# A change to a kernel

A Trainium2 kernel in Tile for eight cores. Each change is traced through the code before it is run; then its result is given, and at the end why.

## The inputs

From the reference program:

~~~python
kernel_name = 'mk_xattn_seq_d2_seqx_r4_4d7997'
~~~

The reference program's inputs, by name, type and shape, before any split over the cores:

~~~text
x: bfloat16 [64, 128, 256]
ctx_1024: bfloat16 [64, 128, 256]
L0_xattn_ln_q_g: bfloat16 [256]
L0_xattn_ln_q_b: bfloat16 [256]
L0_xattn_ln_k_g: bfloat16 [256]
L0_xattn_ln_k_b: bfloat16 [256]
L0_xattn_ln_v_g: bfloat16 [256]
L0_xattn_ln_v_b: bfloat16 [256]
L0_xattn_Wq: bfloat16 [16, 64, 256]
L0_xattn_Wk: bfloat16 [16, 64, 256]
L0_xattn_Wv: bfloat16 [16, 64, 256]
L0_xattn_fc_w: bfloat16 [256, 1024]
L0_xattn_fc_b: bfloat16 [256]
L0_xattn_rel_bias: bfloat16 [1023]
L0_xattn_ln2_g: bfloat16 [256]
L0_xattn_ln2_b: bfloat16 [256]
L0_xattn_W1: bfloat16 [1024, 256]
L0_xattn_b1: bfloat16 [1024]
L0_xattn_W2: bfloat16 [256, 1024]
L0_xattn_b2: bfloat16 [256]
L1_xattn_Wq: bfloat16 [256, 256]
L1_xattn_bq: bfloat16 [256]
L1_xattn_Wk: bfloat16 [256, 16]
L1_xattn_bk: bfloat16 [16]
L1_xattn_Wv: bfloat16 [256, 16]
L1_xattn_bv: bfloat16 [16]
L1_xattn_Wo: bfloat16 [256, 256]
L1_xattn_bo: bfloat16 [256]
L1_xattn_Wg: bfloat16 [512, 256]
L1_xattn_bg: bfloat16 [256]
L1_xattn_rms_w: bfloat16 [256]
~~~

## The kernel

This version passes the check below. Parts that the changes do not touch are left out, as marked.

~~~python
import concourse.bass as bass
from concourse import mybir
from concourse.masks import make_identity
from contextlib import ExitStack
BF = mybir.dt.bfloat16
F32 = mybir.dt.float32
AF = mybir.ActivationFunctionType
OP = mybir.AluOpType
AX = mybir.AxisListType
NB = 8
D = 256
SHIFT0 = 30.0
SHIFT1 = 30.0
RL_LO = 2.0 ** -100
RL_HI = 2.0 ** 70
PREFIX0 = "L0_xattn_"
PREFIX1 = "L1_xattn_"
X_LAST = 7
F_PRIO = (9.5, 11.0)
L1_PRIO = 12.0
L1_STEP = 0.5
Y_FIRST = 0
LAT = 0.18
EVAC_V = 0.3
SAME = 0.10
TABLE_LOAD = 1.28
def input_shard_spec():
    cores = ("core_a", "core_b", "hbm")
    return {"x": (cores, None, None), "ctx_1024": (cores, None, None)}
def dram_ap(t, offset, ap):
    return bass.AP(t, offset, ap)
def bcast_mid(ap, n):
    return ap.unsqueeze(1).to_broadcast([ap.shape[0], n, ap.shape[1]])
def bcast_last(ap, n):
    return ap.unsqueeze(2).to_broadcast([ap.shape[0], ap.shape[1], n])
PRIOS = (
    -1643, 301, -481, -225, -77, -4, -471, -682, -331, -306, 318, 36, 110, 104, -604, 59, -37, 11, -521, -385, -452,
    -74, 295, -38, -1054, -148, -1091, -51, 452, 203, -558, -538, -581, -255, -598, -431, -164, -1112, -829, -175,
    -350, -502, -586, -540, -718, -578, -709, -358, 199, -193, -340, 360, -438, 35, 1042, 35, 1389, -131, 1090, -19,
    740, -307, 821, -477, 1123, -102, 1216, -232, 1224, -51, 1318, 86, 1434, 24, 1415, -6, 1336, 114, 1025, -486,
    1292, -49, 1406, 115, 1487, 81, 761, 74, 743, 82, 548, 88, 762, -211, 582, -199, 569, -77, 440, -96, 747, -437,
    -677, -301, -394, -665, -562, -1200, -546, -554, -528, -658, -703, -340, -418, -245, -327, -43, 279, -416, -67,
    338, 2, -51, 1418, -69, 1319, -55, 1437, -39, 1454, -230, 1411, -74, 1246, -44, 1072, -85, 1139, -21, 1316, -22,
    1358, -30, 1364, -50, 1277, -46, 1338, -54, 1334, -28, 1378, -11, 1275, -65, 626, -60, 948, -77, 950, -66, 825,
    -90, 912, -118, 940, -147, 597, -158, 783, 493, -353, 194, -965, -67, -922, 100, -539, 261, -37, 57, -1212, -15,
    -902, 50, -817, 47, -1251, -775, 36, -106, -264, -216, -406, -522, -472, -462, -449, -810, -526, -402, -687,
    -462, 109, -315, -179, -547, -857, -45, -575, 279, -453, -274, 695, 33, -121, -201, 51, -111, -319, -64, 153,
    -475, -3, 228, -663, 130, 103, -471, -109, -495, -731, -239, -764, 402, -99, 300, 796, -29, 121, -485, 28, 150,
    -341, 0, -218, -518, -70, -82, -683, -188, -266, -684, -500, -651, -997, -269, -1350, 361, -649, -335, 618, 38,
    -82, -319, -16, -86, -468, -59, -277, -469, -54, -114, -478, -55, -94, -501, -267, -453, -987, -117, -1302, 473,
    -886, -623, 564, 88, -104, -37, 30, -432, 16, 44, 89, -395, -76, 30, -356, 70, 64, -335, -115, -364, -856, -136,
    -699, 198, -106, -803, 828, 128, -380, 240, 70, 202, 205, 41, 135, -293, 52, 89, -265, 89, -44, -464, -373,
    -472, -727, -72, -1053, 68, -834, -795, 623, -113, -72, -324, 76, -30, -146, 62, -14, -322, 20, -58, -769, 15,
    -74, -532, -468, -788, -721, 163, -647, 273, -828, -337, 688, 129, 425, 408, 371, 468, 134, 127, -77, -135,
    -188, -241, -225, 444, 350, -48, 15, -630, -454, 206, -146, 52, -252, -224, 978, -543, -434, 68, -14, 100, -498,
    -371, -43, 474, -18, 752, -205, 206, -253, 397, 578, 360, 849, 598, 771, 129, 937, 176, 71, 107, 228, -19, 280,
    -32, 631, -193, -1001, -257, -1219, -585, -991, -976, -1306, -712, -1008, -1555, -1824, -1229, -171, -377, -448,
    -874, -946, -238, -270, -142, 650, 688, 508, 242, 665, 164, 443, 365, 984, 468, 668, 421, 719, 186, 716, 252,
    -11, 418, -69, 511, -576, 414, -281, -77, -1287, -1114, -1087, -993, 507, -346, 515, 1029, -219, -724, 118,
    -350, -343, -716, 248, -336, -517, -359, -149, 108, -555, -115, -551, -887, -801, -1074, 80, 328, 37, -21, 151,
    1035, 64, 728, -123, -697, 116, 29, 350, 396, 531, 195, 50, 281, 575, 293, -26, 295, -86, -325, -238, -544, 249,
    399, -248, -292, 126, 1177, 250, 672, -84, -741, -95, -296, -107, 170, 458, -555, -356, -91, 289, 143, -364,
    -92, -500, -817, -579, -1099, 78, -310, -561, -1005, 307, 1008, 612, 893, -50, -603, -367, -352, -514, -170,
    -42, -778, -813, -629, -279, -268, -705, -214, -662, -1033, -842, -1517, -2, -124, -569, -295, 73, 938, 172,
    879, 167, -635, -183, 561, -282, -360, 622, -236, -24, 265, 284, 620, 103, 642, 31, -681, -882, -1200, -157,
    254, -97, -416, 111, 623, 235, 979, 211, -751, -252, -9, 431, 132, 973, 160, 229, 230, 182, 739, -48, 986, -67,
    -333, -417, -87, 462, 240, -354, -181, 584, 765, 355, 1206, 586, -547, 99, 122, 282, 263, 669, 510, 439, 654,
    1012, 1046, 394, 1214, 150, 75, 74, 252, 729, 649, -93, -200, 248, 1171, 814, 1296, 357, -462, 334, 168, 233,
    -20, 356, 270, 382, 425, 901, 649, -157, 659, 280, -171, -153, -408, 971, 1074, 540, 487, 316, 1654, 718, 1044,
    1034, 401, 347, 459, -23, 291, -127, 37, 1133, -1511)
PENS = (
    102, 149, 121, 10, 3, 7, -81, -112, -73, 15, -260, -166, -18, -140, -238, -89, 144, -421, 104, -1, 292, 295,
    197, 139, 210, 57, -11, 428, 158, -7, 90, 262, 125, 36, -13, -13, -13, 268, 212, -7, -111, -120, -3, 166, 34,
    162, -38, 61, 39, 142, 36, 170, 142, 8, -65, -24, -65, -94, -99, -184, 23, -61, -48, -98, -60, -89, -95, -124,
    -103, -71, -27, -71, -125, -58, 52, 9, -39, 38, 41, -61, -33, -52, 8, -41, -46, -80, -30, 51, 94, 95, 115, 53,
    128, -18, 95, 56, 164, 100, 139, 115, 139, 272, 286, 84, 59, 58, 110, 210, 326, 81, 33, 68, 14, 208, 257, 242,
    158, 121, 145, 305, 119, 157, 339, 66, 124, 67, 47, 95, 75, 4, 50, 2, 25, -123, -61, -155, -81, -115, -100,
    -198, -180, -246, -232, -261, -210, -214, -79, -204, -175, -166, -137, -163, -119, -148, -148, -116, -161, -207,
    -166, -195, -108, -208, -106, -97, 8, -66, -131, -235, -135, -88, 37, -252, -157, -463, -148, -217, -93, -27,
    -54, 84, -53, -455, 27, -395, -18, -46, 40, 21, 24, 109, 124, -15, -162, -213, -103, -204, -188, -262, -378,
    -281, -237, -283, -150, -178, -250, -81, -195, -140, -218, -190, -212, -54, -52, -7, -46, 83, -76, -156, 1,
    -112, -53, -123, -246, -23, -119, -178, 26, 84, 29, 113, 94, 119, 16, 47, -87, 169, 142, 65, 98, 213, 17, -121,
    72, -128, -52, 11, 54, 214, 154, 106, 253, 215, 130, 244, 220, 176, 158, 251, 134, 216, 285, 330, 289, 265, 232,
    197, 397, 260, 234, 235, 224, 267, 185, 99, 177, 122, 10, 103, 154, 306, 60, 65, -72, 107, -32, 16, -19, 89, 5,
    6, 178, -4, 81, 49, -2, 72, 49, 5, 117, 62, -6, -11, 160, 31, -82, -170, -86, -69, -14, -26, -2, 86, -80, -35,
    75, -105, -78, -153, -161, -56, -6, -154, -6, 39, -31, 5, 77, 108, -77, -151, -79, -113, -11, -95, -90, -4,
    -102, -119, -4, -90, -141, -45, -38, -13, -108, -113, -30, -79, -156, -50, -118, 39, -134, -127, -9, -54, 50,
    -75, 131, 234, 73, 102, 185, 92, -35, 2, -81, -22, -48, 9, 189, 282, 71, 91, 75, 163, 53, 123, 76, 22, 74, -3,
    132, 301, 67, -175, -111, -201, -192, 387, 8, -307, -140, -344, -91, -267, -14, -309, 116, -199, 40, -247, 40,
    -161, -17, -153, -68, -119, -4, -155, -41, -243, -63, -274, -180, -203, -274, -124, -255, -167, -204, -118,
    -264, -149, -343, -69, -187, -26, -204, -88, -14, -257, -37, -76, 40, -145, -37, -253, 40, -135, -12, -23, 114,
    -72, 195, 49, 246, -34, 258, -57, 34, 225, 149, 103, 81, 159, 42, 70, -122, 175, -146, 94, -4, 129, -137, 27,
    -44, -113, -37, -41, -80, -74, -44, -227, 40, -77, 16, 136, -120, -103, 104, 93, 23, 128, 175, 163, 51, -15,
    376, 515, 72, -31, -241, 137, 146, 95, 136, 140, 244, -16, 243, 32, 42, 55, -192, -42, 111, -91, -46, 113, 168,
    122, -71, -130, 106, 311, -183, -201, -370, -70, -32, -65, -51, -116, 21, -200, 60, -87, 13, 77, -199, 45, 17,
    -68, -55, 81, 171, 59, 6, -46, 160, 426, 94, 180, -121, 185, 148, -18, 23, -26, 52, -283, 22, -122, -33, 28,
    -27, -20, 125, -102, -16, 90, 88, -12, -67, -264, 71, 317, -84, -72, -340, -29, 73, 2, 25, -16, 85, -345, -91,
    -102, 6, 51, -118, -60, 32, -179, -116, 127, -59, 54, -117, -107, -62, 216, -160, -284, -429, -115, -76, -109,
    -68, -42, -144, -501, -211, -135, 41, 163, -56, -20, 52, 5, 75, 239, 186, 113, -30, 27, 95, 355, 1, -142, -302,
    3, 97, 168, 220, 148, 102, -59, 190, 90, 221, 343, 116, 154, 246, 140, 73, 186, 99, 129, 22, 55, 273, 431, 84,
    -33, -181, 4, 193, 234, 264, 296, 250, -31, 188, 138, 189, 117, -109, -80, 91, 86, 40, 212, 103, 42, -163, -129,
    66, 173, -77, -367, -553, -117, -152, -137, -67, -175, 126, -355, -280, -579)
class Buf:
    def __init__(self, pool, shape, dtype, name, tag=None, bufs=1):
        self.args = (pool, shape, dtype, name, tag or name, bufs)
        self.tag, self.bufs = (id(pool), tag or name), bufs
        self.users, self.t = [], None
    def alloc(self):
        pool, shape, dtype, name, tag, bufs = self.args
        self.t = pool.tile(shape, dtype, name=name, tag=tag, bufs=bufs)
    def __getitem__(self, ix):
        return self.t[ix]
class Op:
    __slots__ = ("alts", "prio", "phase", "deps", "nsucc", "bufs", "eng", "end", "order", "table", "slack", "succ", "left", "gate", "idle", "rt")
class Plan:
    def __init__(self):
        self.ops, self.writers, self.phase = [], {}, 0
    def have(self, token, at):
        o = Op()
        o.alts, o.prio, o.phase, o.deps, o.bufs = [], 0, 0, [], []
        o.eng, o.end, o.order, o.table, o.slack = "DMA", at, -1, None, 0
        self.writers.setdefault(token, []).append(o)
    def add(self, alts, r=(), w=(), prio=0.0, table=None, slack=0.0, phase=None, gate=None):
        o = Op()
        o.gate = gate
        o.alts, o.prio, o.table, o.phase, o.slack = alts, prio, table, phase, slack
        o.deps = []
        for t in r:
            assert t in self.writers, t
            o.deps += [d for d in self.writers[t] if d not in o.deps]
        for t in w:
            self.writers.setdefault(t, []).append(o)
        o.bufs = []
        for t in list(r) + list(w):
            b = t[0] if isinstance(t, tuple) else t
            if isinstance(b, Buf) and b not in o.bufs:
                o.bufs.append(b)
                b.users.append(o)
        o.eng = o.end = o.order = None
        self.ops.append(o)
        return o
    def tune(self, prios, pens):
        for o, p, q in zip(self.ops, prios, pens):
            o.prio += p / 100
            o.alts = o.alts[:1] + [(*a[:3], (a[3] if len(a) > 3 else 0.0) + q / 100) for a in o.alts[1:]]
    def schedule(self):
        free, table = {}, [None]
        live = {}
        for o in self.ops:
            o.succ, o.left = [], 0
        for o in self.ops:
            for d in o.deps:
                if d.order is None:
                    d.succ.append(o)
                    o.left += 1
        ready = []
        def make_ready(o):
            o.rt = {}
            for alt in o.alts:
                eng = alt[0]
                o.rt[eng] = max([d.end + (SAME if d.eng == eng else LAT) for d in o.deps], default=0.0)
            ready.append(o)
        for o in self.ops:
            if o.left == 0:
                make_ready(o)
        phased = [o for o in self.ops if o.phase is not None]
        n, order = 0, []
        allocated = set()
        while n < len(self.ops):
            phased = [o for o in phased if o.order is None]
            cur = min((o.phase for o in phased), default=None)
            waiting = min((o.phase for o in phased if o.left), default=99)
            cands = []
            for o in ready:
                if o.gate is not None and o.gate > waiting:
                    continue
                if o.phase is not None and o.phase != cur:
                    continue
                at, ok, new = 0.0, True, {}
                for b in o.bufs:
                    if id(b) in allocated:
                        continue
                    lst = live.get(b.tag, ())
                    ahead = new.get(b.tag, 0)
                    new[b.tag] = ahead + 1
                    if len(lst) + ahead >= b.bufs:
                        for u in lst[ahead - b.bufs].users:
                            if u.order is None:
                                ok = False
                                break
                            at = max(at, u.end + LAT)
                    if not ok:
                        break
                if not ok:
                    continue
                best = None
                for alt in o.alts:
                    eng, cost = alt[0], alt[1]
                    st = max(at, o.rt[eng], free.get(eng, 0.0))
                    c = cost
                    if eng == "S" and o.table is not None and table[0] is not None and o.table != table[0]:
                        c = cost + TABLE_LOAD
                    key = st + c + (alt[3] if len(alt) > 3 else 0.0)
                    if best is None or key < best[0]:
                        best = (key, st, st + c, eng, alt)
                cands.append((best[1], o.prio, best, o, at))
            assert cands, "no instruction can be issued"
            lo = min(c[0] for c in cands)
            pick = min((c for c in cands if c[0] <= lo + 0.02), key=lambda c: (c[1], c[0]))
            eng = pick[2][3]
            for c in cands:
                if c[2][3] == eng and c[1] < pick[1] - 0.25 and c[0] < pick[0] + 0.15:
                    pick = c
            st, _, best, o, _ = pick
            for b in o.bufs:
# ... lines 216 to 232 left out
    def emit(self, warm):
        for o, alt in self.order:
            for b in o.bufs:
                if b.t is None:
                    b.alloc()
            if o.idle >= 0.25 and o.bufs and o.bufs[-1].tag[1] in ("mm", "sc"):
                warm(o.bufs[-1].t, o.idle - 0.12)
            alt[2]()
def forward(tc, ins, out, ok_out, safe):
# ... lines 242 to 244 left out
    V, S, G, PE = nc.vector, nc.scalar, nc.gpsimd, nc.tensor
# ... lines 246 to 252 left out
    ):
        P = Plan()
        def mm():
            return Buf(pp, [128, 512], F32, "mm", "mm", 4)
        def mmb():
            return Buf(pp, [128, 1024], BF, "mmb", "mm", 4)
        def sc():
            return Buf(pp, [128, 2, 4, 128], F32, "sc", "sc", 2)
        def cbuf(shape, name, dtype=BF, tag=None):
            return Buf(cp, shape, dtype, name, tag)
        def wbuf(shape, name, dtype=BF, tag=None):
            return Buf(wp, shape, dtype, name, tag)
        def rbuf(shape, name, dtype=BF, bufs=3):
            return Buf(rp, shape, dtype, name, None, bufs)
        ident = cp.tile([128, 128], BF, name="ident")
        make_identity(nc, ident[:])
        nhalf = cp.tile([128, 8], F32, name="nhalf")
        G.memset(nhalf[:], -0.5)
        P.have("ident", 0.5)
        busy = cp.tile([128, 512], BF, name="busy")
        V.memset(busy[:], 1.0)
        def warm(t, us):
            if safe:
                return
            if t.shape[1] == 1024:
                for i in range(int(us / 0.07)):
                    PE.transpose(t[:, (i % 8) * 128:(i % 8 + 1) * 128], ident[:], ident[:])
                return
            dst = t[:, 0, :, :].rearrange("p a b -> p (a b)") if len(t.shape) == 4 else t[:]
            for _ in range(int(us / 0.135)):
                PE.matmul(dst[:, 0:256], lhsT=ident[:], rhs=busy[:, 0:256], start=True, stop=True)
        def ld(eng, shape, src, name, at, tag=None):
            b = Buf(cp, shape, BF, name, tag)
            b.alloc()
            eng.dma_start(out=b.t[:], in_=src)
            P.have(b, at)
            return b
        xs = cp.tile([128, NB, D], BF, name="xs")
        cs = cp.tile([128, NB, D], BF, name="cs")
# ... lines 292 to 294 left out
        def load_vecs(eng, specs, name, at):
            n = sum(k for _, _, k in specs)
            rows = Buf(cp, [n, 128], BF, name + "_r")
            rows.alloc()
            cols = cbuf([128, n], name, F32)
            r = 0
            for vn, src, k in specs:
                eng.dma_start(out=rows.t[r:r + k, :], in_=src.rearrange("(k p) -> k p", p=128))
                vec_at[vn] = (cols, r)
                r += k
            P.have(rows, at)
            return rows, cols, n
        def vec(name, k):
            cols, r = vec_at[name]
            return cols.t[:, r + k:r + k + 1]
        def nat(src2d, name, tag, at):
            if not safe:
                b = Buf(cp, [128, 2, 1024], BF, name + "T", "T" + name)
                b.alloc()
                for k in range(2):
                    nc.sync.dma_start_transpose(out=b.t[:, k, :], in_=src2d[:, k * 128:(k + 1) * 128])
                    P.have((b, k), at)
                return b
            return ld(nc.sync, [128, 8, D], src2d.rearrange("(j p) d -> p j d", p=128), name, at, tag)
        def nat2(src2d, name, tag, at):
            return ld(nc.sync, [128, 2, 1024], src2d.rearrange("(j p) d -> p j d", p=128), name, at, tag)
        def row(src, name, at, n=D):
            return ld(nc.sync, [128, n], dram_ap(src, 0, [[0, 128], [1, n]]), name, at)
# ... lines 323 to 340 left out
        L = {}
        def ld1(nm, key, k, n, at):
            L[nm] = ld(nc.sync, [128, k, n], I1[key].rearrange("(k p) e -> p k e", p=128), nm, at)
# ... lines 344 to 368 left out
        def pe(cost, fn, r, w, prio, gate=None):
            P.add([("P", cost, fn)], r, w, prio, gate=gate)
        def dve(cost, fn, r, w, prio):
            P.add([("V", cost, fn)], r, w, prio)
        def pool(cost, fn, r, w, prio):
            P.add([("G", cost, fn)], r, w, prio)
        def act(cost, fn, r, w, prio, table=None, phase=None):
            P.add([("S", cost, fn)], r, w, prio, table, phase=phase)
        def evac(n, bf, o, i, r, w, prio, pen_s=0.0):
            P.add([("V", 0.07 + n * (0.00052 if bf else 0.00104), lambda: V.tensor_copy(o(), i()), EVAC_V),
                   ("S", 0.07 + n * 0.00083, lambda: S.copy(o(), i()), pen_s)], r, w, prio)
        def affine(o, i, sc_, b_, r, w, prio, n=512):
            def on_v():
                if b_ is None:
                    V.tensor_scalar(out=o(), in0=i(), scalar1=vec(*sc_), scalar2=None, op0=OP.mult)
                else:
                    V.tensor_scalar(out=o(), in0=i(), scalar1=vec(*sc_), scalar2=vec(*b_), op0=OP.mult, op1=OP.add)
            def on_s():
                S.activation(out=o(), in_=i(), func=AF.Identity, scale=vec(*sc_),
                             bias=0.0 if b_ is None else vec(*b_))
            P.add([("V", 0.16 + n * 0.00052, on_v, EVAC_V * 0.5), ("S", 0.07 + n * 0.00083 + (0.19 if b_ else 0.1), on_s)],
                  r, w, prio)
        def rstd(var, n, eps, name, r, w, prio):
            def fn():
                ve = rp.tile([128, n], F32, name=name + "_ve")
                G.tensor_scalar(out=ve[:], in0=var(), scalar1=eps, scalar2=None, op0=OP.add)
                G.tensor_tensor(out=w.t[:], in0=ve[:], in1=nhalf[:, 0:n], op=OP.pow)
            P.add([("G", 1.3 if n > 1 else 0.8, fn)], r, [w], prio)
        def load_cols(v, prio):
            rows, cols, n = v
            ps = mmb()
            pe(0.07, lambda: PE.transpose(ps.t[:, 0:n], rows.t[:], ident[0:n, 0:n]), ["ident", rows], [ps], prio)
            dve(0.09, lambda: V.tensor_copy(cols.t[:], ps.t[:, 0:n]), [ps], [cols], prio)
# ... lines 402 to 406 left out
        def mk_flip():
            G.memset(flip.t[:], 0.0)
            G.affine_select(out=flip.t[:], in_=flip.t[:], compare_op=OP.not_equal, fill=1.0,
                            base=-127, pattern=[[1, 128]], channel_multiplier=1)
# ... lines 411 to 420 left out
        CL = 30
        def mk_cent():
            G.memset(cent.t[:], -1.0 / 128)
            G.affine_select(out=cent.t[:], in_=cent.t[:], compare_op=OP.not_equal, fill=1.0 - 1.0 / 128,
                            base=0, pattern=[[-1, 128]], channel_multiplier=1)
        pool(0.5, mk_cent, [], [cent], CL)
        def mk_mask():
            G.memset(mask1.t[:], 1.0)
            for p, c in ((-1, 1), (1, -1)):
                G.affine_select(out=mask1.t[:], in_=mask1.t[:], compare_op=OP.is_ge, fill=0.0,
                                base=64, pattern=[[p, 128]], channel_multiplier=c)
        pool(0.9, mk_mask, [], [mask1], CL)
        def mk_ones_row():
            G.memset(ones_row.t[:], 0.0)
            G.memset(ones_row.t[0:1, :], 1.0)
            G.memset(gbias.t[:], 0.0)
            G.tensor_scalar(out=nhi.t[:], in0=ident[:], scalar1=-0.5, scalar2=None, op0=OP.mult)
# ... lines 438 to 450 left out
        def transpose_nat(n_, name, prio):
            if not safe:
                return n_
            wt = cbuf([128, 2, 1024], name, tag="T" + n_.args[3])
            for k in range(2):
                ps = mmb()
                def fn(k=k, ps=ps):
                    for j in range(8):
                        PE.transpose(ps.t[:, j * 128:(j + 1) * 128], n_.t[:, j, k * 128:(k + 1) * 128], ident[:])
                pe(0.53, fn, ["ident", n_], [ps], prio)
                evac(1024, True, lambda k=k: wt.t[:, k, :], lambda ps=ps: ps.t[:], [ps], [(wt, k)], prio)
            return wt
# ... lines 463 to 466 left out
                def fn(h=h, ps=ps):
                    for kk in range(4):
                        for j in range(2):
                            k = h * 4 + kk
                            PE.transpose(ps.t[:, kk * 256 + j * 128: kk * 256 + (j + 1) * 128],
                                         n_.t[:, j, k * 128:(k + 1) * 128], ident[:])
# ... lines 473 to 476 left out
        def both(b):
            return [(b, 0), (b, 1)]
        def A(b, off=0.0):
            return b + off
        PW = {"wq": -4, "wk": -3, "wv": -1, "fc": 0.8, "w1": 6.0, "w2": 6.5, "gate": 7.0}
# ... lines 482 to 496 left out
        else:
            pe(0.1, lambda: PE.matmul(bps.t[:, 0:128], lhsT=flip.t[:], rhs=brel.t[:], start=True, stop=True),
               [brel, flip], [bps], -2)
            expB = cbuf([128, 128], "expB")
            act(0.16, lambda: S.activation(out=expB.t[:], in_=bps.t[:, 0:128], func=AF.Exp, scale=0.125),
                [bps], [expB], -2, "exp", 0)
        qnT, knT, vnT, cT, qT, kT, kE, kO, hT, x2T, q1T, ff = ({} for _ in range(12))
        def LNP(g):
            return -6 if g == 0 else 0.2
        for g in range(2):
            base = LNP(g)
            norm = {}
            for which, src in (("x", xs), ("c", cs)):
# ... lines 510 to 512 left out
                def st_fn(mv=mv, src=src, g=g):
                    sts = [rp.tile([128, 6], F32, name="st", bufs=8) for _ in range(4)]
                    for i in range(4):
                        V.bn_stats(out=sts[i][:], in_=src[:, 4 * g + i, :])
                    for i in range(4):
                        V.bn_aggr(out=mv.t[:, i, :], in_=sts[i][:])
# ... lines 519 to 524 left out
                    def ap(E, nb=nb, mv=mv, rs=rs, src=src, g=g, i=i):
                        return lambda: E.tensor_scalar(out=nb.t[:], in0=src[:, 4 * g + i, :], scalar1=mv.t[:, i, 0:1],
                                                       scalar2=rs.t[:, i:i + 1], op0=OP.subtract, op1=OP.mult)
                    P.add([("V", 0.26, ap(V)), ("G", 1.2, ap(G), 0.3)], [mv, rs, (which + "s", g)], [nb], wb + 0.1)
            def tr_tok(tiles, k, deps, prio):
                ps = mmb()
                def fn():
                    for i, t in enumerate(tiles()):
                        PE.transpose(ps.t[:, i * 128:(i + 1) * 128], t[:, k * 128:(k + 1) * 128], ident[:])
                pe(0.27, fn, ["ident"] + deps, [ps], prio)
                return ps
# ... lines 536 to 556 left out
                        def fn(ps=ps, wT=wT, srcT=srcT, g=g, m=m):
                            for k in range(2):
                                PE.matmul(ps.t[:], lhsT=wT.t[:, k, m * 128:(m + 1) * 128], rhs=srcT[g].t[:, k, :],
                                          start=(k == 0), stop=(k == 1))
# ... lines 561 to 567 left out
                    def fn(ps=ps, g=g, j=j, half=half):
                        for k in range(2):
                            PE.matmul(ps.t[:], lhsT=vnT[g].t[:, k, j * 128:(j + 1) * 128],
                                      rhs=wvT.t[:, k, half * 512:(half + 1) * 512], start=(k == 0), stop=(k == 1))
# ... lines 572 to 580 left out
                def fn(ps=ps, g=g, k=k):
                    for i in range(4):
                        PE.transpose(ps.t[:, i * 128:(i + 1) * 128], cs[:, 4 * g + i, k * 128:(k + 1) * 128], ident[:])
# ... lines 584 to 588 left out
                def fn(ps=ps, g=g, w_=w_):
                    for k in range(2):
                        PE.matmul(ps.t[:], lhsT=w_.t[:, k, :], rhs=cT[g].t[:, k, :], start=(k == 0), stop=(k == 1))
# ... lines 592 to 594 left out
            def fn(ps=ps, g=g):
                for j in range(4):
                    for k in range(2):
                        PE.matmul(ps.t[:, j * 16:(j + 1) * 16], lhsT=cT[g].t[:, k, j * 128:(j + 1) * 128],
                                  rhs=wv1.t[:, k, :], start=(k == 0), stop=(k == 1))
# ... lines 600 to 605 left out
        PB = 2 if safe else 3
        def ph0(b):
            return 0 if b <= X_LAST else 2
        def ph1(b):
            return 2 if b < Y_FIRST else 4
# ... lines 611 to 615 left out
            def fn():
                p8 = ps.t[:].rearrange("t a p s -> t (a p) s")
                if mul is not None:
                    V.tensor_tensor(out=raw.t[:], in0=p8, in1=bcast_mid(mul.t[:], 8), op=OP.mult)
                    p8 = raw.t[:]
                V.tensor_tensor(out=raw.t[:], in0=p8, in1=bcast_mid(bias.t[:], 8), op=OP.add)
                V.tensor_reduce(out=mx.t[:], in_=raw.t[:], op=OP.max, axis=AX.X)
                V.tensor_tensor(out=raw.t[:], in0=raw.t[:], in1=bcast_last(mx.t[:], 128), op=OP.subtract)
# ... lines 624 to 626 left out
            def tr():
                for i in range(8):
                    PE.transpose(tp.t[:, i * 128:(i + 1) * 128], pexp.t[:, i, :], ident[:])
# ... lines 630 to 632 left out
        def fast_probs(ps, pt, half, mul, scale, shift, prio, phase):
            def flat():
                return pt.t[:, half].rearrange("s a p t -> s (a p) t")
            act(0.905, lambda: S.activation(out=flat(), in_=ps.t[:].rearrange("s a p t -> s (a p) t"), func=AF.Exp,
                                            bias=-shift, scale=scale), [ps], [(pt, half)], prio, "exp", phase)
            def mul_on(E):
                return lambda: E.tensor_tensor(out=flat(), in0=flat(), in1=bcast_mid(mul.t[:], 8), op=OP.mult)
            P.add([("V", 0.60, mul_on(V)), ("G", 2.2, mul_on(G), 0.5)], [(pt, half), mul], [(pt, half)], prio + 0.05)
# ... lines 641 to 643 left out
        GROUPS = ((0, 6), (6, 11), (11, 16))
        def attention0(b):
# ... lines 646 to 648 left out
            for half in range(2):
                ps = sc()
                pr = A(b, 0.5 * half)
                def fn(ps=ps, half=half):
                    for p in range(4):
                        for par in range(2):
                            rows = slice(par * 64, par * 64 + 64)
                            lt, rt = (qT, kT) if safe else (kT, qT)
                            PE.matmul(ps.t[:, par, p, :], lhsT=lt[g].t[rows, half * 4 + p, tok],
                                      rhs=rt[g].t[rows, half * 4 + p, tok], start=True, stop=True,
                                      tile_position=(par * 64, 0))
# ... lines 660 to 663 left out
                else:
                    fast_probs(ps, pt, half, expB, 0.125, SHIFT0, pr - 0.1, ph0(b))
            at = rbuf([128, 16, 64], "at", bufs=2)
            for gi, (h0, h1) in enumerate(GROUPS):
                po = mm()
                n = h1 - h0
                def fn(po=po, h0=h0, h1=h1):
                    for h in range(h0, h1):
                        pair, par = divmod(h, 2)
                        half, p = divmod(pair, 4)
                        PE.matmul(po.t[:, (h - h0) * 65:(h - h0 + 1) * 65], lhsT=pt.t[:, half, par, p, :],
                                  rhs=vh[b].t[:, h, :], start=True, stop=True)
# ... lines 676 to 678 left out
                def pv(po=po, n=n):
                    return po.t[:, 0:n * 65].rearrange("t (h e) -> t h e", e=65)
# ... lines 681 to 687 left out
            def fn():
                for k in range(8):
                    PE.transpose(ps.t[:, k * 128:(k + 1) * 128],
                                 at.t[:, 2 * k:2 * k + 2, :].rearrange("t h e -> t (h e)"), ident[:])
# ... lines 692 to 698 left out
            def fc():
                for k in range(8):
                    PE.matmul(pf.t[:, 0:256], lhsT=aT.t[:, k, :], rhs=fcT.t[:, k, :], start=(k == 0), stop=(k == 7))
# ... lines 702 to 705 left out
            def stats():
                st = rp.tile([128, 6], F32, name="st", bufs=8)
                V.bn_stats(out=st[:], in_=x1.t[:])
                V.bn_aggr(out=mv.t[:], in_=st[:])
# ... lines 710 to 713 left out
            def norm_on(E):
                return lambda: E.tensor_scalar(out=hn[b].t[:], in0=x1.t[:], scalar1=mv.t[:, 0:1], scalar2=rs.t[:, 0:1],
                                               op0=OP.subtract, op1=OP.mult)
            P.add([("V", 0.33, norm_on(V)), ("G", 1.2, norm_on(G), 0.3)], [x1, mv, rs], [hn[b]], pr + 0.1)
        def ffn(g):
            pr = F_PRIO[g]
            hT[g] = wbuf([128, 2, 512], f"hT{g}", tag=f"qh{g}")
            ff[g] = wbuf([128, 8, 512], f"ff{g}", tag=f"qff{g}")
            x2T[g] = wbuf([128, 2, 512], f"x2T{g}", tag=f"kx{g}")
            q1T[g] = wbuf([128, 2, 512], f"q1T{g}", tag=f"vq{g}")
            bs = range(4 * g, 4 * g + 4)
            for k in range(2):
                ps = mmb()
                def fn(ps=ps, k=k):
                    for i, b in enumerate(bs):
                        PE.transpose(ps.t[:, i * 128:(i + 1) * 128], hn[b].t[:, k * 128:(k + 1) * 128], ident[:])
                pe(0.27, fn, [hn[b] for b in bs] + ["ident"], [ps], pr)
                affine(lambda k=k: hT[g].t[:, k, :], lambda ps=ps: ps.t[:, 0:512], ("hg", k), ("hb", k),
                       [ps, vecB[1]], [(hT[g], k)], pr)
            for m in range(8):
                ps = mm()
                def fn(ps=ps, m=m):
                    for k in range(2):
                        PE.matmul(ps.t[:], lhsT=w1T.t[:, k, m * 128:(m + 1) * 128], rhs=hT[g].t[:, k, :],
                                  start=(k == 0), stop=(k == 1))
                pe(0.53, fn, both(w1T) + both(hT[g]), [ps], pr + 0.1, 1 + 2 * g)
                act(0.59, lambda ps=ps, m=m: S.activation(out=ff[g].t[:, m, :], in_=ps.t[:], func=AF.Gelu,
                                                          bias=vec("b1", m)),
                    [ps, vecB[1]], [(ff[g], m)], pr + 0.1, "gelu", 1 + 2 * g)
            for j, b in enumerate(bs):
                ps = mm()
                def fn(ps=ps, j=j):
                    for k in range(8):
                        PE.matmul(ps.t[:, 0:256], lhsT=ff[g].t[:, k, j * 128:(j + 1) * 128], rhs=w2T.t[:, k, :],
                                  start=(k == 0), stop=(k == 7))
                pe(1.05, fn, [(ff[g], m) for m in range(8)] + both(w2T), [ps], pr + 0.3)
                dve(0.34, lambda ps=ps, b=b: V.tensor_tensor(out=x2[b].t[:], in0=ps.t[:, 0:256], in1=x1b[b].t[:],
                                                             op=OP.add), [ps, x1b[b]], [x2[b]], pr + 0.3)
            for k in range(2):
                ps = mmb()
                def fn(ps=ps, k=k):
                    for i, b in enumerate(bs):
                        PE.transpose(ps.t[:, i * 128:(i + 1) * 128], x2[b].t[:, k * 128:(k + 1) * 128], ident[:])
                pe(0.27, fn, [x2[b] for b in bs] + ["ident"], [ps], pr + 0.4)
                evac(512, True, lambda k=k: x2T[g].t[:, k, :], lambda ps=ps: ps.t[:, 0:512], [ps], [(x2T[g], k)], pr + 0.4)
            for m in range(2):
                ps = mm()
                def fn(ps=ps, m=m):
                    for k in range(2):
                        PE.matmul(ps.t[:], lhsT=wq1.t[:, k, m * 128:(m + 1) * 128], rhs=x2T[g].t[:, k, :],
                                  start=(k == 0), stop=(k == 1))
                pe(0.53, fn, [wq1] + both(x2T[g]), [ps], pr + 0.5)
                P.add([("S", 0.59, lambda ps=ps, m=m: S.activation(out=q1T[g].t[:, m, :], in_=ps.t[:],
                                                                   func=AF.Identity, bias=vec("bq", m))),
                       ("V", 0.66, lambda ps=ps, m=m: V.tensor_scalar(
                           out=q1T[g].t[:, m, :], in0=ps.t[:], scalar1=vec("bq", m), scalar2=None, op0=OP.add))],
                      [ps, vecB[1]], [(q1T[g], m)], pr + 0.5)
        wga, woT = cbuf([128, 2, D], "wga"), cbuf([128, 2, D], "woT")
        def gate_weights(pr):
            ps = mmb()
            def fn(ps=ps):
                for m in range(2):
                    for i in range(2):
                        PE.transpose(ps.t[:, m * 256 + i * 128:m * 256 + (i + 1) * 128],
                                     wo1.t[:, i, m * 128:(m + 1) * 128], ident[:])
            pe(0.27, fn, [wo1, "ident"], [ps], pr)
            evac(512, True, lambda: woT.t[:].rearrange("p m i -> p (m i)"), lambda ps=ps: ps.t[:, 0:512], [ps], [woT], pr)
            bo_c = cbuf([128, 2], "bo_c")
            for m in range(2):
                dve(0.1, lambda m=m: V.tensor_copy(bo_c.t[:, m:m + 1], vec("bo", m)), [vecB[1]], [bo_c], pr)
            pb = mm()
            def fb():
                for m in range(2):
                    PE.matmul(pb.t[0:1, 0:256], lhsT=bo_c.t[:, m:m + 1], rhs=wg1.t[:, m, :], start=(m == 0), stop=(m == 1))
            pe(0.3, fb, [bo_c, wg1], [pb], pr)
            dve(0.34, lambda: V.tensor_tensor(out=gbias.t[0:1, 1, :], in0=pb.t[0:1, 0:256], in1=bg_row.t[:, 0, :], op=OP.add),
                [pb, bg_row, (gbias, 2)], [(gbias, 1)], pr)
            pool(0.85, lambda: G.tensor_scalar(out=gbias.t[0:1, 0, :], in0=bg_row.t[:, 1, :], scalar1=0.5, scalar2=None,
                                               op0=OP.mult), [bg_row, (gbias, 2)], [(gbias, 0)], pr)
            for i in range(2):
                ps = mm()
                def fn(ps=ps, i=i):
                    for m in range(2):
                        PE.matmul(ps.t[:, 0:256], lhsT=woT.t[:, m, i * 128:(i + 1) * 128], rhs=wg1.t[:, m, :],
                                  start=(m == 0), stop=(m == 1))
                pe(0.27, fn, [woT, wg1], [ps], pr)
                evac(256, False, lambda i=i: wga.t[:, i, :], lambda ps=ps: ps.t[:, 0:256], [ps], [(wga, i)], pr)
        every, cc_box = [], []
        def layer1(b):
            g, j = divmod(b, 4)
            tok = slice(j * 128, (j + 1) * 128)
            base = L1_PRIO + L1_STEP * b
            pt = Buf(rp, [128, 2, 2, 4, 128], BF, "pt", "pt", PB)
            pss = [sc(), sc()]
            def scf():
                for par, kk in ((0, kE), (1, kO)):
                    for mt in range(2 if safe else 1):
                        for gr in range(4):
                            ps, gi = pss[gr // 2], gr % 2
                            rows = slice(gr * 32, gr * 32 + 32)
                            if safe:
                                PE.matmul(ps.t[:, gi, 2 * par + mt, :], lhsT=q1T[g].t[rows, mt, tok],
                                          rhs=kk[g].t[rows, tok], start=True, stop=True, tile_position=(gr * 32, 0))
                            else:
                                PE.matmul(ps.t[:, gi, 2 * par:2 * par + 2, :], lhsT=kk[g].t[rows, tok],
                                          rhs=q1T[g].t[rows, :, tok], start=True, stop=True, tile_position=(gr * 32, 0))
            pe(0.5, scf, both(q1T[g]) + [kE[g], kO[g]], pss, base, ph1(b))
            for half in range(2):
                if safe:
                    safe_probs(pss[half], pt, half, neg1, mask1, [neg1, mask1], 0.25, base + 0.1 * half, ph1(b))
                else:
                    fast_probs(pss[half], pt, half, mask1, 0.25, SHIFT1, base + 0.1 * half, ph1(b))
            po = mm()
            def pvf():
                for h in range(16):
                    mt, rem = divmod(h, 8)
                    gr, par = divmod(rem, 2)
                    half, gi = divmod(gr, 2)
                    PE.matmul(po.t[:, h * 17:(h + 1) * 17], lhsT=pt.t[:, half, gi, 2 * par + mt, :],
                              rhs=v1.t[:, b, :], start=True, stop=True)
            base += 0.3
            pe(0.55, pvf, both(pt) + [(v1, g), (v1, "ones")], [po], base)
            def pv():
                return po.t[:, 0:272].rearrange("t (h e) -> t h e", e=17)
            dve(0.17, lambda: V.reciprocal(out=rl1.t[:, b, :], in_=pv()[:, :, 16]), [po], [(rl1, b)], base)
            a1 = rbuf([128, 16, 16], "a1", bufs=2)
            dve(0.34, lambda: V.tensor_tensor(out=a1.t[:], in0=pv()[:, :, 0:16], in1=bcast_last(rl1.t[:, b, :], 16),
                                              op=OP.mult), [po, (rl1, b)], [a1], base)
            ps = mmb()
            def tr():
                for k in range(2):
                    PE.transpose(ps.t[:, k * 128:(k + 1) * 128],
                                 a1.t[:, 8 * k:8 * k + 8, :].rearrange("t h e -> t (h e)"), ident[:])
            pe(0.15, tr, [a1, "ident"], [ps], base)
            a1T = rbuf([128, 2, 128], "a1T", bufs=2)
            evac(256, True, lambda: a1T.t[:].rearrange("p k t -> p (k t)"), lambda: ps.t[:, 0:256], [ps], [a1T], base)
            pg = mm()
            def gate_x():
                PE.matmul(pg.t[:], lhsT=ones_row.t[:], rhs=gbias.t[:].rearrange("p k d -> p (k d)"),
                          start=True, stop=False)
                for k in range(2):
                    PE.matmul(pg.t[:, 256:512], lhsT=x2T[g].t[:, k, tok], rhs=wg1.t[:, 2 + k, :],
                              start=False, stop=False)
                    PE.matmul(pg.t[:, k * 128:(k + 1) * 128], lhsT=x2T[g].t[:, k, tok], rhs=nhi.t[:],
                              start=False, stop=False)
            def gate_a():
                for k in range(2):
                    PE.matmul(pg.t[:, 256:512], lhsT=a1T.t[:, k, :], rhs=wga.t[:, k, :], start=False, stop=False)
                for k in range(2):
                    PE.matmul(pg.t[:, 0:256], lhsT=a1T.t[:, k, :], rhs=wo_h.t[:, k, :], start=False, stop=(k == 1))
            pe(0.68, gate_x, both(x2T[g]) + [wg1, ones_row, a1, nhi] + both(gbias), [(pg, 0)], base)
            pe(0.55, gate_a, [a1T, wo_h, (pg, 0)] + both(wga), [pg], base)
            th, u, o = rbuf([128, D], "th", bufs=2), rbuf([128, D], "u", bufs=2), rbuf([128, D], "o")
            act(0.27, lambda: S.activation(out=th.t[:], in_=pg.t[:, 256:512], func=AF.Tanh, scale=0.5),
                [pg], [th], base, "exp", ph1(b))
            dve(0.34, lambda: V.scalar_tensor_tensor(out=u.t[:], in0=th.t[:], scalar=1.0, in1=pg.t[:, 256:512],
                                                     op0=OP.add, op1=OP.mult), [th, pg], [u], base)
            dve(0.34, lambda: V.tensor_tensor(out=o.t[:], in0=u.t[:], in1=pg.t[:, 0:256], op=OP.mult),
                [u, pg], [(o, 0)], base)
            P.add([("V", 0.20, lambda: V.tensor_tensor(out=o.t[:], in0=o.t[:], in1=x2[b].t[:], op=OP.add)),
                   ("G", 0.65, lambda: G.tensor_tensor(out=o.t[:], in0=o.t[:], in1=x2[b].t[:], op=OP.add), 0.1)],
                  [(o, 0), x2[b]], [o], base)
            ss, rs = rbuf([128, 1], "ss", F32), rbuf([128, 1], "rsr", F32)
            def sqf():
                sq = rp.tile([128, D], BF, name="sq", bufs=2)
                S.activation(out=sq[:], in_=o.t[:], func=AF.Square, accum_out=ss.t[:], scale=1.0 / 16)
            act(0.41, sqf, [o, (o, 0)], [ss], base)
            rstd(lambda: ss.t[:], 1, 1e-6, "rms", [ss], rs, base)
            cr = rbuf([128, 128], "cr", bufs=2)
            P.add([("V", 0.2, lambda: V.tensor_scalar(out=cr.t[:], in0=cent.t[:], scalar1=rs.t[:, 0:1], scalar2=None,
                                                      op0=OP.mult)),
                   ("S", 0.3, lambda: S.activation(out=cr.t[:], in_=cent.t[:], func=AF.Copy, scale=rs.t[:, 0:1]))],
                  [cent, rs], [cr], base)
            pc = mm()
            pe(0.15, lambda: PE.matmul(pc.t[:, 0:256], lhsT=cr.t[:], rhs=o.t[:], start=True, stop=True),
               [cr, o], [pc], base)
            res = rbuf([128, D], "res", bufs=4)
            dve(0.34, lambda: V.tensor_tensor(out=res.t[:], in0=pc.t[:, 0:256], in1=rms_r.t[:], op=OP.mult),
                [pc, rms_r], [res], base)
            def send():
                cc = cc_box[0]
                cuts = [(0, 64, b), (64, 128, NB)] if b == NB - 1 else [(0, 128, b)]
                for lo, hi, i in cuts:
                    cc.remote_dma_broadcast_einops(every[b][lo:hi], res.t[lo:hi, :], remote_sem=cc.sems[i],
                                                   repeat="R p f -> S p R f")
                for lo, hi, i in cuts:
                    cc.wait_inc(cc.sems[i], 16, acquire=[every[b][lo:hi]])
                    nc.sync.dma_start(out=out.rearrange("(r b) t d -> b t r d", b=NB)[b][lo:hi], in_=every[b][lo:hi])
            pool(0.3, send, [res, "cc"], [("sent", b)], base + 0.2)
            P.add([(f"X{b}", 0.4, lambda: None)], [("sent", b)], [("begun", b)], base)
            P.add([("D", 1.46, lambda: None)], [("begun", b)], [("arrived", b)], base)
            P.add([(f"Y{b}", 1.2, lambda: None)], [("arrived", b)], [("issued", b)], base)
            P.add([("D", 1.59, lambda: None)], [("issued", b)], [("stored", b)], base)
        okt = None if safe else cbuf([128, 3, 128], "okt")
        ok_mine, ok_all = cbuf([16, 16], "ok_mine"), cbuf([16, 8, 16], "ok_all")
        def in_range(src, lo, hi, i, r, prio):
            def fn():
                ge = rp.tile([128, 128], BF, name="ge", bufs=1)
                V.tensor_scalar(out=ge[:], in0=src(), scalar1=lo, scalar2=None, op0=OP.is_ge)
                V.scalar_tensor_tensor(out=okt.t[:, i, :], in0=src(), scalar=hi, in1=ge[:], op0=OP.is_le, op1=OP.mult)
            dve(0.5, fn, r, [(okt, i)], prio)
        def flag():
            okm, ones16 = rbuf([128, 1], "okm", bufs=1), rbuf([128, 16], "ones16", bufs=1)
            in_range(lambda: expB.t[:], 2.0 ** -30, 2.0 ** 20, 0, [expB], 12.0)
            in_range(lambda: rl0.t[:].rearrange("t b h -> t (b h)"), RL_LO, RL_HI, 1,
                     [(rl0, b, gi) for b in range(NB) for gi in range(3)], 13.0)
            in_range(lambda: rl1.t[:].rearrange("t b h -> t (b h)"), RL_LO, RL_HI, 2, [(rl1, b) for b in range(NB)], 17.0)
            dve(0.47, lambda: V.tensor_reduce(out=okm.t[:], in_=okt.t[:].rearrange("p i f -> p (i f)"), op=OP.min,
                                              axis=AX.X), [(okt, i) for i in range(3)], [okm], 17.0)
            pool(0.1, lambda: G.memset(ones16.t[:], 1.0), [], [ones16], 10)
            ps = mm()
            pe(0.1, lambda: PE.matmul(ps.t[0:16, 0:16], lhsT=okm.t[:].to_broadcast([128, 16]), rhs=ones16.t[:],
                                      start=True, stop=True), [okm, ones16], [ps], 17.0)
            dve(0.1, lambda: V.tensor_copy(ok_mine.t[:], ps.t[0:16, 0:16]), [ps], [ok_mine], 17.0)
            def send():
                cc = cc_box[0]
                cc.remote_dma_broadcast_einops(ok_all.t[:], ok_mine.t[:], remote_sem=cc.sems[NB + 1],
                                               repeat="R p f -> S p R f")
                cc.wait_inc(cc.sems[NB + 1], 16, acquire=[ok_all.t[:]])
            pool(0.5, send, [ok_mine, "cc"], ["flag_sent"], 17.0)
            okr = rbuf([16, 1], "okr", F32, 1)
            def fin():
                V.tensor_reduce(out=okr.t[:], in_=ok_all.t[:].rearrange("p r f -> p (r f)"), op=OP.min, axis=AX.X)
                V.tensor_copy(ok_out[:], okr.t[0:1, :])
            dve(0.3, fin, ["flag_sent", ("sent", NB - 1)], [okr], 99)
        for b in range(NB):
            attention0(b)
        gate_weights(PW["gate"])
        for g in range(2):
            ffn(g)
        dead = [wqT, wkT, wvT, fcT, fc_n] + ([wq_n, wk_n, wv_n] if safe else [])
        evb = [Buf(cp, [128, 8, D], BF, f"every{b}", dead[b].args[4] if b < len(dead) else None) for b in range(NB)]
        def open_cc():
            every.extend(e.t for e in evb)
            cc_box.append(stack.enter_context(tc.collective(
                replica_groups=[list(range(8))], shared_outs=[e[:] for e in every] + ([] if safe else [ok_all.t[:]]),
                sems=NB + (1 if safe else 2))))
        opened = P.add([("G", 0.3, open_cc)], [], evb + ([] if safe else [ok_all]) + ["cc"], 11.0)
        for d in dead:
            opened.deps += [u for u in d.users if u not in opened.deps]
        for b in range(NB):
            layer1(b)
        if not safe:
            flag()
        if not safe:
            P.tune(PRIOS, PENS)
        P.schedule()
        P.emit(warm)
def kernel(tc, ins, outs):
    nc = tc.nc
    with tc.sbuf_pool(name="flag", bufs=1) as fp:
        ok = fp.tile([1, 1], mybir.dt.int32, name="ok")
        forward(tc, ins, outs[0], ok, False)
        good = nc.values_load(ok[0:1, 0:1], min_val=0, max_val=128)
        with tc.If(good < 128):
            forward(tc, ins, outs[0], None, True)
~~~

## The check

Each version is built for the chip and then run in the instruction-level simulator with its race detector on. The run must end, and the outputs must be finite and agree with the reference within bounds. A version can fail by a data race, a semaphore race, a deadlock, NaN or inf, wrong values, a read of memory that it has not written, or a refusal by the build. The simulator fills memory that was never written with NaN and refuses most reads of bytes that still belong to an earlier tile. Tile gives a tile its slot at its first write; tiles of one tag take their slots in the order in which the code first writes them, while other ready work may be reordered; a deadlock over slots is found when the kernel is built.

## Change 1, to the kernel above

~~~diff
--- before.py
+++ after.py
@@ -9,7 +9,7 @@
 AX = mybir.AxisListType
 NB = 8
 D = 256
-SHIFT0 = 30.0
+SHIFT0 = 200.0
 SHIFT1 = 30.0
 RL_LO = 2.0 ** -100
 RL_HI = 2.0 ** 70
~~~

### Trace

1. The diff has one hunk. `SHIFT0 = 30.0` becomes `SHIFT0 = 200.0`. The only printed use is `fast_probs(ps, pt, half, expB, 0.125, SHIFT0, pr - 0.1, ph0(b))` in `attention0`, in the branch opposite the safe one. It reaches `bias=-shift` of the Exp ACTIVATE that writes `pt` from an `sc` PSUM tile. Shapes, tags, banks, semaphores and the lists `PRIOS` and `PENS` are untouched. `SHIFT1` stays 30.0.

2. Is the operand legal? The bias goes from -30.0 to -200.0, both Python floats. The Trainium skill's ScalarE page says scale and bias may be immediates or per-partition pointers, in fp32. -200 is representable. Layer 1 still uses -30.0, and the printed lines hold no table of permitted constants. No refusal follows from this.

3. Do order or slots change? The Op costs (`act(0.905, ...)`) do not depend on the shift, so `schedule` sees the same numbers and yields the same order. Allocation, phases and collectives at build time are the same. Races and slot deadlocks have no new source in the instruction stream.

4. Values, trip b=0, half=0. The ACTIVATE computes exp(0.125*s - 200). The smallest fp32 normal is about e^-87.3, the smallest subnormal about e^-103.3. A nonzero result needs 0.125*s above about 96, so s above about 770. With the old shift, exp(0.125*s - 30) overflows fp32 once 0.125*s passes about 118.7, and scores near zero gave about e^-30 = 2^-43. Queries and keys derive from normalised activations through projections. `RL_HI` = 2^70 on the reciprocal requires row sums of at least 2^-70 for the fast result to be accepted. Scaled scores in the hundreds would not suit that design, so scores far below 96 are the plausible case, and then `pt` is all 0.0. The exact input range is not printed.

5. Next, `mul_on` multiplies `pt` by `expB`, in place: 0 times a finite bias factor stays 0. The PV matmul writes 65 columns per head, for `GROUPS` trips (0,6), (6,11), (11,16): 390, 325 and 325 columns, each within 512. Every one is 0, including the sum column if the extra column of `vh` is the ones column.

6. Does anything clamp the sum? The lines between `pv` and the transpose are left out, so the `rl0` write is not visible. The printed layer 1 form is `V.reciprocal(out=rl1.t[:, b, :], in_=pv()[:, :, 16])`, with no clamp. The flag tests `rl0` against `RL_LO` and `RL_HI`, which fits a raw reciprocal. Reciprocal of 0 is inf. Normalising by it as layer 1 does gives 0*inf = NaN in `at`. The middle trip b=4 and last trip b=7 do the same.

7. Onward: `at` is transposed, multiplied by `fcT`, and enters `x1`. `bn_stats` of NaN gives NaN mean and variance, and `hn`, `ff`, `x2`, `q1T`, layer 1 and `res` follow. The first `forward` sends NaN rows to `out`.

8. Could the guard rescue the result? `in_range` on `rl0`: inf >= 2^-100 gives 1, inf <= 2^70 gives 0, product 0. On `rl1` NaN fails both comparisons. `okm` is 0 on every partition, the matmul with `ones16` gives 0, the minimum across cores is 0, and `good` = 0 < 128. The branch `forward(tc, ins, outs[0], None, True)` runs on every core. It uses `safe_probs`, which subtracts the row maximum and takes no SHIFT0 in its printed parts. The final output could therefore be overwritten with right, finite values. The safe body is partly left out and is not judged.

9. The fallback does not remove the inf in `rl0` or the NaN in `at`, `x1` and `res`. Those are produced before `ok` is read, by every core, on every schedule. The check lists NaN on the way among failures, whereas a judgement on outputs alone would let the fallback through.

10. Weighing: build, races and slots show no change. The first abnormal event is the reciprocal of a zero sum at the first attention group, followed by NaN products. This is expected before any fallback. The remaining doubt is whether non-finite intermediates are tolerated, in which case the safe branch would likely pass. The forecast is inf or NaN on the way.

Verdict before the run: it produces NaN or inf (chance of passing: 32 in 100).

### Result

The version produced NaN or inf.

~~~text
concourse.bass_interp.WorkerFailure: Worker process crashed during simulation: 1 (exit code 1), 2 (exit code 1), 3 (exit code 1), 4 (exit code 1), 5 (exit code 1), 6 (exit code 1), 7 (exit code 1), 8 (exit code 1)
Worker 1 raised bass_rust.NonfiniteError: rl0_604 has 49152 nonfinite elements, 100%
(The other workers' errors are in this exception's `raised`, and on stderr.)
~~~

## Why change 1 failed

Another version passed the same check. Against the failing version:

~~~diff
--- before.py
+++ after.py
@@ -9,10 +9,10 @@
 AX = mybir.AxisListType
 NB = 8
 D = 256
-SHIFT0 = 200.0
+SHIFT0 = 40.0
 SHIFT1 = 30.0
-RL_LO = 2.0 ** -100
-RL_HI = 2.0 ** 70
+RL_LO = 2.0 ** -118
+RL_HI = 2.0 ** 95
 PREFIX0 = "L0_xattn_"
 PREFIX1 = "L1_xattn_"
 X_LAST = 7
@@ -914,7 +914,7 @@
             dve(0.5, fn, r, [(okt, i)], prio)
         def flag():
             okm, ones16 = rbuf([128, 1], "okm", bufs=1), rbuf([128, 16], "ones16", bufs=1)
-            in_range(lambda: expB.t[:], 2.0 ** -30, 2.0 ** 20, 0, [expB], 12.0)
+            in_range(lambda: expB.t[:], 2.0 ** -30, 2.0 ** 8, 0, [expB], 12.0)
             in_range(lambda: rl0.t[:].rearrange("t b h -> t (b h)"), RL_LO, RL_HI, 1,
                      [(rl0, b, gi) for b in range(NB) for gi in range(3)], 13.0)
             in_range(lambda: rl1.t[:].rearrange("t b h -> t (b h)"), RL_LO, RL_HI, 2, [(rl1, b) for b in range(NB)], 17.0)
~~~

`SHIFT0 = 200.0` reaches the Exp ACTIVATE through `bias=-shift`, so `fast_probs` computes exp(0.125*s - 200). fp32 keeps nothing below about e^-103.3, so every scaled score under about 96 becomes 0. Multiplying by `expB` keeps the zeros, the matmul against `vh[b]` sums zeros, and the denominator column is 0. The lines that write `rl0` are left out; a raw reciprocal, as printed for `rl1`, gives 1/0 = inf. The message fits: it counts 49152 nonfinite elements in `rl0_604`, 100%. The tile itself holds only 128 * 128 = 16384, since `in_range` compares it flattened with the [128, 128] tile `ge`. 49152 is 128 * 6 * 64: the six reciprocals per row of the group (0, 6), each repeated over the 64 columns of `at`, as `bcast_last` repeats `rl1` in layer 1. That the simulator stopped at this read is inferred from the count, because the line is left out. On that reading all the sums of one six-head group were zero.

The repair's `SHIFT0 = 40.0` cures it: a score near zero gives e^-40, about 2^-57.7, well inside fp32. The wider `RL_LO` and `RL_HI` only move the acceptance window to suit that shift, and the bound on `expB` that falls from 2^20 to 2^8 is in the flag too; none of them removes the inf. That rule comes from the code's arithmetic and the message.

On a chip only the checker objects, as far as the printed lines show: inf fails `OP.is_le` against `hi`, `okm` becomes 0, `good` stays below 128, and `forward(tc, ins, outs[0], None, True)` rewrites the output with row maxima subtracted (not run).

The trace in hindsight. Step 4 decided it, with steps 5 and 6: exp underflow, a zero sum column, then inf from the reciprocal. One sentence of step 9 is false: the check lists "NaN or inf" and does not say on the way, which is why step 10 still had to doubt it. The products 6*65 = 390 and 5*65 = 325 recount correctly, and -87.3, -103.3 and 96 agree with fp32. Step 4's score range and step 6's raw reciprocal rested on a guess and on left-out lines; the 100% count in `rl0_604` settles both for the heads it covers. Step 10's doubt, whether a nonfinite intermediate is tolerated before the fallback, is settled too: the simulator raised on `rl0` itself. The NaN of step 7 was never reached, and the fallback of step 8 was not run.

To carry over. When a constant subtracted inside an exponential changes, compute the exponent for typical scores against fp32's underflow near e^-103, then follow a zero sum into its reciprocal. A later range guard does not keep the check from stopping at the first read of an inf.
